# A change to a kernel

A Trainium2 kernel in raw Bass. Each change is traced through the code before it is run; then its result is given, and at the end why.

## The inputs

From the reference program:

~~~python
kernel_name = 'mk_sandwich_d2_jaxref_r8_517e64'
~~~

The reference program's inputs, by name, type and shape:

~~~text
L0_attn_x: float32 [4, 1024, 128]
L0_attn_Wq: float32 [128, 128]
L0_attn_bq: float32 [128]
L0_attn_Wk: float32 [128, 128]
L0_attn_bk: float32 [128]
L0_attn_Wv: float32 [128, 128]
L0_attn_bv: float32 [128]
L0_attn_Wo: float32 [128, 128]
L0_attn_bo: float32 [128]
L0_ffn_Wg: float32 [16, 128]
L0_ffn_W1: float32 [16, 128, 128]
L0_ffn_W2: float32 [16, 64, 128]
L0_ffn_Ws1: float32 [128, 256]
L0_ffn_Ws2: float32 [128, 128]
L1_attn_norm_w: float32 [128]
L1_attn_skip_w: float32 [256, 128]
L1_attn_in_w: float32 [256, 128]
L1_attn_conv_w: float32 [256, 1, 4]
L1_attn_conv_b: float32 [256]
L1_attn_Wd1: float32 [64, 256]
L1_attn_Wd2_w: float32 [256, 64]
L1_attn_Wd2_b: float32 [256]
L1_attn_WB: float32 [16, 256]
L1_attn_WC: float32 [16, 256]
L1_attn_A_log: float32 [256, 16]
L1_attn_W_D: float32 [256]
L1_attn_out_w: float32 [128, 256]
L1_ffn_gate_w: float32 [8, 128]
L1_ffn_w1: float32 [8, 341, 128]
L1_ffn_w2: float32 [8, 341, 128]
L1_ffn_w3: float32 [8, 128, 341]
~~~

## The kernel

This version passes the check below. Parts that the changes do not touch are left out, as marked.

~~~python
from contextlib import ExitStack
import concourse.bass as bass
from concourse import mybir
ALU = mybir.AluOpType
ACT = mybir.ActivationFunctionType
F32 = mybir.dt.float32
BF16 = mybir.dt.bfloat16
F32R = mybir.dt.float32r
AX_X = mybir.AxisListType.X
P = 128
TILES = 32
BATCHES = 4
TB = 8
GT = 4
GROUPS = 8
GW = GT * P
EPS = 1e-5
HEADS, HD = 16, 8
E0, H0 = 16, 64
PAIRS = E0 // 2
BLK0 = PAIRS + 1
E1, H1 = 8, 341
NCH = 3
BLK1 = E1 * NCH
BLKS, EXPERTS, ROWS = (BLK0, BLK1), (E0, E1), (PAIRS, E1)
ROUTING = 20
PIECE = 3
N = 16
DD = 64
TAPS = 4
ARENA = 30794
def wait(eng, sem, value):
    if isinstance(value, int) and value <= 0:
        return
    eng.wait_ge(sem, value)
def wait_alone(eng, carrier, *pairs):
    for sem, value in pairs:
        wait(eng, sem, value)
    carrier()
def pipeline(eng, slots, peel, emit, longest=2):
    for b in range(peel):
        emit(b, lambda s, lag, b=b: b * slots + s >= lag)
    with eng.Fori(peel, BATCHES) as b:
        emit(b, lambda s, lag: True)
    emit(BATCHES, lambda s, lag: s < lag)
    if longest > slots:
        emit(BATCHES + 1, lambda s, lag: s + slots < lag)
def program(nc, A, out, stages=4):
    with ExitStack() as ctx:
        def sb(name, shape, dt=F32):
            return ctx.enter_context(nc.sbuf_tensor(name, shape, dt))
        def sem(name):
            return ctx.enter_context(nc.semaphore(name))
        X = sb("X", [P, TILES, P])
        MV = sb("MV", [P, TILES, 2])
        RS = sb("RS", [P, TILES])
# ... lines 57 to 97 left out
        one = sb("one", [P, 2])
# ... lines 99 to 103 left out
        def in_place(*tensors):
            with ExitStack() as scope:
                return [scope.enter_context(nc.sbuf_tensor(*t)) for t in tensors]
# ... lines 107 to 127 left out
        BUF = (moe_buffers(0), moe_buffers(1))
        used = [0]
        def carve(*shape):
            n = 1
            for d in shape:
                n *= d
            ap = arena[:, used[0]:used[0] + n]
            used[0] += n
            assert used[0] <= ARENA, used[0]
            names = "abcde"[:len(shape)]
            if len(shape) == 1:
                return ap
            return ap.rearrange("p (" + " ".join(names) + ") -> p " + " ".join(names),
                                **{names[k]: shape[k] for k in range(1, len(shape))})
# ... lines 142 to 166 left out
        mdx = carve(2, 2, GW)
        mbc = carve(GW)
        mparts = carve(GW).bitcast(BF16).rearrange("p (q t) -> p q t", q=2)
        mBs = carve(4, GW)
        mdB = carve(4, 2, GW)
# ... lines 172 to 176 left out
        PS = ctx.enter_context(nc.psum_tensor("PS", [P, 8, 512], F32))
        def bank(k, n=512, p=P):
            return PS[0:p, k, 0:n]
        def bank_tiles(k, w=P):
            return PS[:, k, 0:GT * w].rearrange("p (t w) -> p t w", w=w)
# ... lines 182 to 188 left out
        ATT = {n: sem(f"a_{n}") for n in (
# ... lines 190 to 192 left out
        F = [{n: sem(f"f{m}_{n}") for n in (
# ... lines 194 to 199 left out
        MAM = {n: sem(f"m_{n}") for n in (
            "scale_step", "ln_ready", "ln_transposed", "lnT_copied", "in_proj_ready", "in_proj_copied",
            "carry_ready", "conv_step", "skip_ready", "skip_silu_ready", "x_silu_ready", "d1_ready", "d1_copied",
            "bc_ready", "bc_copied", "bc_rest_ready", "bc_part_ready", "d2_ready", "d2_copied", "abs_ready", "exp_ready", "one_plus_exp_ready",
            "log_ready", "correction_ready", "delta_partly_ready", "delta_ready", "delta_x_ready", "b_spread",
            "b_copied", "c_spread", "delta_x_b_ready", "decay_ready", "half_scanned", "state_c_ready",
            "state_added", "gated_ready", "diagonal_ready", "out_proj_ready", "residual_ready", "a_ready", "state_kept")}
        EPN = 4
        def group(T, g):
            return T[:, bass.ds(GT * g, GT)]
        def xt(i):
            return X[:, bass.ds(i, 1), :].rearrange("p a d -> p (a d)")
        def mean(i):
            return MV[:, bass.ds(i, 1), 0:1].rearrange("p a c -> p (a c)")
        def wide(ap, n):
            return ap.rearrange("p (t o) -> p t o", o=1).to_broadcast([P, GT, n])
        carriers = [0, 0]
        def pool_carrier():
            k = carriers[0] = (carriers[0] + 1) % 8
            nc.gpsimd.tensor_tensor(carried[:, k:k + 1], one[:, 0:1], one[:, 0:1], ALU.mult)
        def dve_carrier():
            k = carriers[1] = (carriers[1] + 1) % 8
            nc.vector.memset(carried[:, 8 + k:9 + k], 0.0)
        def pool_x_rstd(pool, st, g):
            n = GROUPS * st + g + 1
            wait(pool, x_stats, n)
            pool.tensor_tensor(vx[:, :], mvx[:, :, 1], eps[:, :], ALU.add).then_inc(vx_ok, 1)
            pool.tensor_copy(group(MV, g), mvx[:, :, :])
            wait_alone(pool, pool_carrier, (vx_ok, n))
            pool.tensor_tensor(group(RS, g), vx[:, :], mhalf[:, :], ALU.pow).then_inc(x_rstd, 1)
        def pool_y_rstd(pool, st, g):
            n = GROUPS * st + g + 1
            wait(pool, y_stats, n)
            pool.tensor_tensor(vy[:, :], mvy[:, :, 1], eps[:, :], ALU.add).then_inc(vy_ok, 1)
            wait(pool, vy_ok, n)
            pool.tensor_tensor(rsy[:, :], vy[:, :], mhalf[:, :], ALU.pow).then_inc(y_rstd, 1)
        def ep_count(st, g, c):
            per = EPN if st < stages - 1 else EPN - 1
            return EPN * GROUPS * st + per * g + c
        def stage_begins(eng, st):
            if st:
                eng.wait_ge(ep, ep_count(st - 1, GROUPS, 0))
        def dve_y_stats(dve, st, g, par):
            wait(dve, ys_ok, GROUPS * st + g + 1)
            wait(dve, y_stats, GROUPS * st + g)
            for t in range(GT):
                i = dve.bn_stats(bny[:, t, :], ys[:, par, t, :])
            i.then_inc(ep, 1)
            wait_alone(dve, dve_carrier, (ep, ep_count(st, g, 1)))
            for t in range(GT):
                i = dve.bn_aggr(mvy[:, t, :], bny[:, t, :])
            i.then_inc(y_stats, 1)
        def dve_x_update(dve, st, g, par):
            wait(dve, y_rstd, GROUPS * st + g + 1)
            for t in range(GT):
                i = dve.tensor_scalar(tmp[:, t, :], ys[:, par, t, :], mvy[:, t, 0:1], rsy[:, t:t + 1],
                                      ALU.subtract, ALU.mult)
            i.then_inc(ep, 1)
            wait(dve, ep, ep_count(st, g, 2))
            dve.tensor_tensor(group(X, g), group(X, g), tmp[:, :, :], ALU.add).then_inc(ep, 1)
        def dve_new_stats(dve, st, g):
            if st < stages - 1:
                dve_x_stats(dve, g, ep, ep_count(st, g, 4), GROUPS * (st + 1) + g, (ep, ep_count(st, g, 3)))
        def dve_x_stats(dve, g, s, n, rstd_before, *before):
            wait_alone(dve, dve_carrier, (x_stats, rstd_before), *before)
            for t in range(GT):
                i = dve.bn_stats(bnx[:, t, :], xt(GT * g + t))
            i.then_inc(s, 1)
            wait_alone(dve, dve_carrier, (s, n), (x_rstd, rstd_before))
            for t in range(GT):
                i = dve.bn_aggr(mvx[:, t, :], bnx[:, t, :])
            i.then_inc(x_stats, 1)
        def dve_ln(dve, dst, i):
            return dve.tensor_scalar(dst, xt(i), mean(i), RS[:, bass.ds(i, 1)], ALU.subtract, ALU.mult)
        consts = (
            (("ident", ident), ("wqkv", wqkv), ("bqkv", bqkv), ("tri", tri), ("heads", heads), ("wo", wo), ("bo", bo)),
            (("rev", rev), ("wg0", wg0), ("pickm", pickm), ("wm0", wm0)),
            (("nw", nw), ("wskip", wskip), ("win", win), ("cb", cb), ("wd2", wd2), ("bd2", bd2), ("wdd", wdd),
             ("taps", taps), ("wd1", wd1), ("wbc", wbc), ("pick", pick), ("alog", alog), ("wout", wout)),
            (("wg1", wg1), ("wm1", wm1)),
        )
        def const_wait(eng, st):
            eng.wait_ge(s_c[st], 16 * len(consts[st]))
        def full(t):
            return t[tuple(slice(None) for _ in t.shape)]
        block = ctx.enter_context(nc.Block())
        @block.sync
        def _(sp):
            for b in range(BATCHES):
                sp.dma_start(X[:, TB * b:TB * b + TB, :], A["x"][b].rearrange("(t p) d -> p t d", p=P)).then_inc(s_x[b], 16)
                if b == 0:
                    for name, dst in consts[0]:
                        sp.dma_start(full(dst), A[name]).then_inc(s_c[0], 16)
            for st in range(1, 4):
                if st == 3:
                    sp.wait_ge(F[0]["low_weights_ready"], BLK0 // PIECE)
                for name, dst in consts[st]:
                    sp.dma_start(full(dst), A[name]).then_inc(s_c[st], 16)
            for g in range(GROUPS):
                sp.wait_ge(ep, ep_count(stages - 1, g, 3))
                sp.dma_start(out.rearrange("b (t p) d -> p (b t) d", p=P)[:, GT * g:GT * g + GT, :],
                             X[:, GT * g:GT * g + GT, :]).then_inc(s_out, 16)
            sp.wait_ge(s_out, 16 * GROUPS)
        @block.gpsimd
        def _(pool):
            pool.memset(ones[:, :], 1.0)
            pool.memset(eps[:, :], EPS)
            pool.memset(one[:, :], 1.0)
            pool.memset(mneg[:, :], -1.0)
            pool.memset(mhalf[:, :], -0.5).then_inc(pool_const, 1)
            pool.wait_ge(pool_const, 1)
            for g in range(2):
                pool_x_rstd(pool, 0, g)
            def attention(b, ok):
                for s in range(TB):
                    if ok(s, 1):
                        i, q = TB * b + s - 1, (s - 1) % 2
                        wait(pool, ATT["feature_ready"], i + 1)
                        wait(pool, ATT["v_copied"], i + 1)
                        wait(pool, ATT["kv_cumulated"], i - 1)
                        k4 = aphi[:, q, P:2 * P].rearrange("p (h o d) -> p h o d", h=HEADS, o=1)
                        v4 = av[:, q, :].rearrange("p (h e o) -> p h e o", h=HEADS, o=1)
                        shape = [P, HEADS, HD, HD]
                        pool.tensor_tensor(akv[:, q, :].rearrange("p (h e d) -> p h e d", e=HD, d=HD),
                                           k4.to_broadcast(shape), v4.to_broadcast(shape), ALU.mult).then_inc(ATT["kv_ready"], 1)
                    if ok(s, 4) and (s - 4) % GT == GT - 1:
                        g = (TB // GT) * b + (s - 4 - (GT - 1)) // GT
                        pool_y_rstd(pool, 0, g)
                    if ok(s, 6) and (s - 6) % GT == GT - 1 and stages > 1:
                        pool_x_rstd(pool, 1, (TB // GT) * b + (s - 6 - (GT - 1)) // GT)
                    if isinstance(b, int) and b == 0 and s < GROUPS - 2:
                        pool_x_rstd(pool, 0, s + 2)
            pipeline(pool, TB, 1, attention)
            def mamba_scales(g):
                step, rs, out3 = MAM["scale_step"], group(RS, g), [group(mr[:, i], g) for i in range(3)]
                neg = mneg[:, 0:1].to_broadcast([P, GT])
                wait_alone(pool, pool_carrier, (x_rstd, GROUPS * 2 + g + 1), (step, 8 * g))
                pool.tensor_tensor(mt[:, 0], rs, rs, ALU.mult).then_inc(step, 1)
                wait_alone(pool, pool_carrier, (step, 8 * g + 1))
                pool.tensor_tensor(mt[:, 1], mt[:, 0], group(MV, g)[:, :, 1], ALU.mult).then_inc(step, 1)
                wait(pool, step, 8 * g + 2)
                pool.tensor_tensor(mt[:, 2], mt[:, 1], eps[:, :], ALU.add).then_inc(step, 1)
                wait(pool, step, 8 * g + 3)
                pool.tensor_tensor(mt[:, 3], mt[:, 2], mhalf[:, :], ALU.pow).then_inc(step, 1)
                wait_alone(pool, pool_carrier, (step, 8 * g + 4))
                pool.tensor_tensor(out3[0], mt[:, 3], rs, ALU.mult).then_inc(step, 1)
                pool.tensor_tensor(mt[:, 4], group(MV, g)[:, :, 0], neg, ALU.mult).then_inc(step, 1)
                wait_alone(pool, pool_carrier, (step, 8 * g + 6))
                pool.tensor_tensor(out3[1], mt[:, 4], out3[0], ALU.mult).then_inc(step, 1)
                pool.tensor_tensor(out3[2], mt[:, 4], rs, ALU.mult).then_inc(step, 1)
            def moe(st, m):
                f, B, buf = F[m], BLKS[m], BUF[m]
                def emit(b, ok):
                    for s in range(2):
                        g = 2 * b + s
                        for k in range(B):
                            if ok(s, 1):
                                kk, par = B * (g - 1) + k, (B * (s - 1) + k) % 2
                                wait(pool, f["product_ready"], kk + 1)
                                wait(pool, f["low_ready"], kk - 1)
                                j = k if m == 0 else k // NCH
                                if j < ROWS[m]:
                                    wait(pool, f["row_copied"], ROWS[m] * (g - 1) + j + 1)
                                    w = buf["cwB"][:, j % 2, :]
                                else:
                                    w = one[:, 0:1].to_broadcast([P, GW])
                                pool.tensor_tensor(buf["weighted"][:, par, :], buf["product"][:, par, :], w,
                                                   ALU.mult).then_inc(f["weighted_ready"], 1)
                            if ok(s, 0) and k == 3:
                                wait(pool, f["lnT_copied"], g + 1)
                                wait(pool, f["up_gate_ready"], B * (g - 1))
                                pool.tensor_tensor(buf["z"][:, s % 2, 1, :], buf["zf"][:, :],
                                                   buf["z"][:, s % 2, 0, :].bitcast(F32), ALU.subtract).then_inc(f["low_ln_ready"], 1)
                            if ok(s, 2) and k == 6:
                                pool_y_rstd(pool, st, g - 2)
                            if ok(s, 3) and k == 1 and st < stages - 1:
                                pool_x_rstd(pool, st + 1, g - 3)
                            if ok(s, 3) and k == 3 and st == 1 and stages > 2:
                                mamba_scales(g - 3)
                stage_begins(pool, st)
                pipeline(pool, 2, 2, emit, longest=3)
            def mamba_prep(s, g, n):
                if n == 1:
                    wait_alone(pool, pool_carrier, (MAM["conv_step"], 6 * g))
                    if s == 0:
                        pool.memset(mxin[:, :, 0:TAPS - 1], 0.0).then_inc(MAM["carry_ready"], 1)
                    else:
                        pool.tensor_copy(mxin[:, :, 0:TAPS - 1], mxin[:, :, GW:GW + TAPS - 1]).then_inc(MAM["carry_ready"], 1)
                if n == 13:
                    wait(pool, MAM["delta_ready"], g + 1)
                    pool.tensor_tensor(mdx[:, s % 2], mdl[:, s % 2], mxs[:, s % 2], ALU.mult).then_inc(MAM["delta_x_ready"], 1)
            def pool_dB(g, par, n):
                kk = N * g + n
                if n == 0:
                    wait(pool, MAM["delta_x_ready"], g + 1)
                wait(pool, MAM["b_copied"], kk + 1)
                wait(pool, MAM["half_scanned"], 2 * (kk - 3))
                pool.tensor_tensor(mdB[:, n % 4], mdx[:, par],
                                   mBs[:, n % 4, :].rearrange("p (o t) -> p o t", o=1).to_broadcast([P, 2, GW]),
                                   ALU.mult).then_inc(MAM["delta_x_b_ready"], 1)
            def keep_state(b, n):
                wait(pool, MAM["half_scanned"], 2 * (N * 2 * b + n + 1))
                pool.tensor_tensor(mhc[:, n, :], mh[:, n % 2, :, GW - 1], one[:, :], ALU.mult).then_inc(MAM["state_kept"], 1)
            def mamba_post(s, g, n):
                if n == 7:
                    pool_y_rstd(pool, 2, g)
                if n == 11 and stages > 3:
                    pool_x_rstd(pool, 3, g)
            def mamba(b, ok):
                for s in range(2):
                    g = 2 * b + s
                    for n in range(N):
                        if ok(s, 2):
                            mamba_post(s, g - 2, n)
                        if s == 1 and ok(s, 1) and n > 0:
                            keep_state(b, n - 1)
                        if ok(s, 1) and n < N - 2:
                            pool_dB(g - 1, (s - 1) % 2, n + 2)
                        if ok(s, 0):
                            mamba_prep(s, g, n)
                            if n >= N - 2:
                                pool_dB(g, s % 2, n - (N - 2))
                    if s == 1 and ok(s, 1):
                        keep_state(b, N - 1)
            if stages > 1:
                moe(1, 0)
            if stages > 2:
                stage_begins(pool, 2)
                pool.wait_ge(MAM["a_ready"], 1)
                pool.tensor_scalar(aneg[:, :, :], aneg[:, :, :], -1.0, None, ALU.mult).then_inc(MAM["a_ready"], 1)
                pipeline(pool, 2, 2, mamba)
            if stages > 3:
                moe(3, 1)
        @block.scalar
        def _(act):
            def attention(b, ok):
                for s in range(TB):
                    q = s % 2
                    i = TB * b + s
                    if ok(s, 0):
                        wait(act, ATT["ln_transposed"], i + 1)
                        wait(act, ATT["v_ready"], i - 1)
                        act.activation(azT[:, q, :], bank(0, P), ACT.Copy).then_inc(ATT["lnT_copied"], 1)
                    if ok(s, 1):
                        wait(act, ATT["q_transposed"], i)
                        wait(act, ATT["state_added"], i - 2)
                        act.activation(aqT[:, 1 - q, :], bank(2, P), ACT.Copy).then_inc(ATT["qT_copied"], 1)
                    if ok(s, 3):
                        wait(act, ATT["o_transposed"], i - 2)
                        wait(act, ATT["y_ready"], i - 4)
                        act.activation(aoT[:, 1 - q, :], bank(0, P), ACT.Copy).then_inc(ATT["oT_copied"], 1)
                    if ok(s, 0):
                        wait(act, ATT["v_ready"], i + 1)
                        wait(act, ATT["kv_ready"], i - 1)
                        act.activation(av[:, q, :], bank(2, P), ACT.Copy).then_inc(ATT["v_copied"], 1)
                        wait(act, ATT["min_ready"], i + 1)
                        wait(act, ATT["feature_ready"], i - 1)
                        act.activation(aex[:, q, :], amn[:, q, :], ACT.Exp).then_inc(ATT["exp_ready"], 1)
                    if ok(s, 3) and (s - 3) % GT == GT - 1:
                        g = (TB // GT) * b + (s - 3 - (GT - 1)) // GT
                        wait(act, ATT["y_ready"], i - 2)
                        wait(act, ep, ep_count(0, g - 1, 2))
                        act.activation(ys[:, ((s - 3) // GT) % 2], bank_tiles(7), ACT.Copy).then_inc(ys_ok, 1)
            pipeline(act, TB, 1, attention)
            def moe(st, m):
                f, B, R, buf = F[m], BLKS[m], ROWS[m], BUF[m]
                def copy_weights(g, par):
                    wait(act, f["weights_transposed"], g + 1)
                    wait(act, f["row_ready"], R * (g - 1))
                    act.activation(buf["cwT"][0:96, par, :], bank(1, GW, 96), ACT.Copy).then_inc(f["weights_copied"], 1)
                def copy_row(g, k, j):
                    wait(act, f["row_ready"], R * g + j + 1)
                    wait(act, f["weighted_ready"], B * g + k - 1 if m == 0 else B * g + k - NCH)
                    act.activation(buf["cwB"][:, j % 2, :], bank(6), ACT.Copy).then_inc(f["row_copied"], 1)
                def prep(s, g, k):
                    if k == 1:
                        wait(act, f["ln_transposed"], g + 1)
                        wait(act, f["logits_ready"], g)
                        wait(act, f["low_ln_ready"], g)
                        wait(act, f["up_gate_ready"], B * (g - 1))
                        act.activation(buf["zf"][:, :], bank(0), ACT.Copy)
                        act.activation(buf["z"][:, s % 2, 0, :], bank(0), ACT.Copy).then_inc(f["lnT_copied"], 1)
                    if k == (3, 5)[m]:
                        E = EXPERTS[m]
                        wait(act, f["logits_shifted"], g + 1)
                        act.activation(buf["ex"][:, :, 0:E], buf["l"][:, :, 0:E], ACT.Exp).then_inc(f["exp_ready"], 1)
                    if m == 1 and k == 15:
                        copy_weights(g, s % 2)
                def post(s, g, k):
                    if k == 3:
                        wait(act, f["block_added"], B * (g + 1))
                        wait(act, f["y_transposed"], g)
                        act.activation(buf["yT"][:, :], bank(7), ACT.Copy).then_inc(f["yT_copied"], 1)
                    if k == 5:
                        wait(act, f["y_transposed"], g + 1)
                        wait(act, ep, ep_count(st, g - 2, 2))
                        act.activation(ys[:, s % 2], bank_tiles(0), ACT.Copy).then_inc(ys_ok, 1)
                def high(kk, par, at):
                    wait(act, f["weighted_ready"], kk + 1)
                    wait(act, f["block_added"], kk - 2)
                    act.activation(buf["a"][:, at, 0, :], buf["weighted"][:, par, :], ACT.Copy).then_inc(f["high_ready"], 1)
                def emit(b, ok):
                    for s in range(2):
                        g = 2 * b + s
                        for k in range(B):
                            kk, par = B * (g - 1) + k, (B * (s - 1) + k) % 2
                            if ok(s, 2) and k == 3:
                                post(s, g - 2, k)
                            if m == 0 and ok(s, 1) and k == 1:
                                copy_row(g - 1, 0, 0)
                            if ok(s, 1):
                                j = k if m == 0 else k // NCH
                                wait(act, f["up_gate_ready"], kk + 1)
                                wait(act, f["product_ready"], kk - 1)
# ... lines 514 to 518 left out
                            if ok(s, 1) and k == 0:
                                if m == 0:
                                    copy_weights(g - 1, (s - 1) % 2)
                                else:
                                    copy_row(g - 1, 0, 0)
                            if ok(s, 0):
# ... lines 525 to 533 left out
            def mamba_decay(g, par, n):
                for h in range(2):
                    wait(act, MAM["delta_ready"], g + 1)
                    wait(act, MAM["half_scanned"], 2 * (N * g + n) - 7 + h)
                    act.activation(mdec[:, n % 4, h, :], mdl[:, par, h, :], ACT.Exp,
                                   scale=aneg[:, h, n:n + 1]).then_inc(MAM["decay_ready"], 1)
            def act_norm(dst, i, bias, scale):
                scales = mr[:, scale, bass.ds(i, 1)] if scale is not None else RS[:, bass.ds(i, 1)]
                return act.activation(dst, xt(i), ACT.Identity, bias=mr[:, bias, bass.ds(i, 1)], scale=scales)
            def mamba_post(s, g, n):
                if n == 2:
                    wait(act, ep, ep_count(2, g - 1, 2))
                    for t in range(GT):
                        i = act_norm(ys[:, s % 2, t, :], GT * g + t, 2, None)
                    i.then_inc(MAM["residual_ready"], 1)
            def mamba_B(g, n):
                kk = N * g + n
                wait(act, MAM["b_spread"], kk + 1)
                wait(act, MAM["delta_x_b_ready"], kk - 3)
                act.activation(mBs[:, n % 4, :], bank(3 + 2 * (n % 2)), ACT.Copy).then_inc(MAM["b_copied"], 1)
            def mamba_prep(s, g, n):
# ... lines 555 to 579 left out
                if n == 8:
# ... lines 581 to 583 left out
                    wait(act, MAM["bc_ready"], g + 1)
                    wait(act, MAM["bc_part_ready"], 2 * g)
                    wait(act, MAM["state_c_ready"], N * (g - 1))
                    act.activation(mbc[:, :], bank(6), ACT.Copy)
                    act.activation(mparts[:, s % 2, :], bank(6), ACT.Copy).then_inc(MAM["bc_copied"], 1)
                if n == 10:
                    wait(act, MAM["delta_ready"], g)
# ... lines 591 to 593 left out
                if n in (10, 12):
                    c, low = (0, 64) if n == 10 else (1, 96)
                    wait(act, MAM["bc_rest_ready"], 2 * g + c + 1)
                    act.activation(mparts[low:P, s % 2, :], mbc[low:P, :], ACT.Copy).then_inc(MAM["bc_part_ready"], 1)
                if n == 10:
                    wait(act, MAM["d2_copied"], 2 * g + 2)
# ... lines 600 to 606 left out
            def mamba(b, ok):
                for s in range(2):
                    g = 2 * b + s
                    for n in range(N):
                        if ok(s, 1):
                            if n < N - 3:
                                mamba_B(g - 1, n + 3)
                            for k in (0, 1, 2) if n == 0 else (n + 2,) if n + 2 < N else ():
                                mamba_decay(g - 1, (s - 1) % 2, k)
                        if ok(s, 2):
# ... lines 617 to 633 left out
        def _(dve):
            def dve_first_stats(g):
                dve.wait_ge(s_x[g // 2], 16)
                dve_x_stats(dve, g, ATT["x_read"], g + 1, g)
            dve_first_stats(0)
            dve_first_stats(1)
            def attention(b, ok):
                for s in range(TB):
# ... lines 642 to 655 left out
                    if ok(s, 2):
# ... lines 657 to 669 left out
                        if s == 2:
                            dve.tensor_copy(ao[:, q, :], ared).then_inc(ATT["o_ready"], 1)
                        else:
                            dve.tensor_tensor(ao[:, q, :], bank(6, P), ared, ALU.add).then_inc(ATT["o_ready"], 1)
                    if ok(s, 0):
# ... lines 675 to 683 left out
                        dve_x_update(dve, 0, g, ((s - 5) // GT) % 2)
                    if ok(s, 6) and (s - 6) % GT == GT - 1:
                        dve_new_stats(dve, 0, (TB // GT) * b + (s - 6 - (GT - 1)) // GT)
                    if isinstance(b, int) and b == 0 and s < GROUPS - 2:
                        dve_first_stats(s + 2)
            const_wait(dve, 0)
            pipeline(dve, TB, 1, attention)
            def routing(m, s, g, part):
                f, E, R, buf = F[m], EXPERTS[m], ROUTING, BUF[m]
                def v(ap):
                    return ap[:, :, 0:E]
                def cwp(i):
                    return buf["cwp"][:, :, 32 * i:32 * i + E]
                lv, ex, p, eq, l2, cw, rest = (v(buf[n]) for n in ("l", "ex", "p", "eq", "l2", "cw", "rest"))
                oh = [buf["oh"][:, j, :, 0:E] for j in range(2)]
                r_m, r_s, r_rs = buf["m"][:, :], buf["s"][:, :], buf["rs"][:, :]
                rank = rev[:, E0 - E:E0].rearrange("p (o e) -> p o e", o=1).to_broadcast([P, GT, E])
                sel = p if m == 0 else lv
                c = [(0, 0, (9, 6)[m], (14, 11)[m])[part]]
                def step(i):
                    i.then_inc(f["routing_step"], 1)
                    c[0] += 1
                    wait(dve, f["routing_step"], R * g + c[0])
                def largest(sel, j):
                    step(dve.tensor_reduce(r_m, sel, AX_X, ALU.max))
                    step(dve.tensor_tensor(eq, sel, wide(r_m, E), ALU.is_ge))
                    step(dve.tensor_tensor(eq, eq, rank, ALU.mult))
                    step(dve.tensor_reduce(r_m, eq, AX_X, ALU.max))
                    step(dve.tensor_tensor(oh[j], rank, wide(r_m, E), ALU.is_equal))
                if part == 0:
                    wait(dve, f["logits_ready"], g + 1)
                    wait(dve, f["weights_ready"], g)
                    dve.tensor_reduce(r_m, bank_tiles(1, E), AX_X, ALU.max).then_inc(f["maximum_ready"], 1)
                    wait(dve, f["maximum_ready"], g + 1)
                    dve.tensor_tensor(lv, bank_tiles(1, E), wide(r_m, E), ALU.subtract).then_inc(f["logits_shifted"], 1)
                if part == 1:
                    wait(dve, f["exp_ready"], g + 1)
                    if m == 0:
                        step(dve.tensor_reduce(r_s, ex, AX_X, ALU.add))
                        step(dve.reciprocal(r_rs, r_s))
                        step(dve.tensor_tensor(p, ex, wide(r_rs, E), ALU.mult))
                    largest(sel, 0)
                    step(dve.scalar_tensor_tensor(l2, oh[0], -1e30, sel, ALU.mult, ALU.add))
                if part == 2:
                    largest(l2, 1)
                if part == 3:
                    step(dve.tensor_tensor(eq, oh[0], oh[1], ALU.add))
                    if m == 0:
                        step(dve.tensor_tensor(cw, eq, p, ALU.mult))
                    else:
                        step(dve.tensor_tensor(eq, eq, ex, ALU.mult))
                        step(dve.tensor_reduce(r_s, eq, AX_X, ALU.add))
                        step(dve.reciprocal(r_rs, r_s))
                        step(dve.tensor_tensor(cw, eq, wide(r_rs, E), ALU.mult))
                    wait(dve, f["weights_transposed"], g)
                    step(dve.tensor_copy(cwp(0), cw))
                    step(dve.tensor_tensor(rest, cw, cwp(0), ALU.subtract))
                    step(dve.tensor_copy(cwp(1), rest))
                    step(dve.tensor_tensor(rest, rest, cwp(1), ALU.subtract))
                    dve.tensor_copy(cwp(2), rest).then_inc(f["weights_ready"], 1)
                    assert c[0] == R
            def moe(st, m):
                f, B, buf = F[m], BLKS[m], BUF[m]
                part_at = ({2: 0, 4: 1, 5: 2, 7: 3}, {3: 0, 7: 1, 9: 2, 11: 3})[m]
                def low(kk, par, at):
                    wait(dve, f["high_ready"], kk + 1)
                    wait(dve, f["block_added"], kk - 2)
                    dve.tensor_tensor(buf["a"][:, at, 1, :], buf["weighted"][:, par, :],
                                      buf["a"][:, at, 0, :].bitcast(F32), ALU.subtract).then_inc(f["low_ready"], 1)
                def emit(b, ok):
                    for s in range(2):
                        g = 2 * b + s
                        for k in range(B):
                            kk, par = B * (g - 1) + k, (B * (s - 1) + k) % 2
                            if ok(s, 0) and k == 0:
                                wait(dve, x_rstd, GROUPS * st + g + 1)
                                wait(dve, f["ln_transposed"], g)
                                for t in range(GT):
                                    i = dve_ln(dve, zs[:, t, :], GT * g + t)
                                i.then_inc(f["ln_ready"], 1)
                            if ok(s, 1):
                                wait(dve, f["silu_ready"], kk + 1)
                                wait(dve, f["weighted_ready"], kk - 1)
                                dve.tensor_tensor(buf["product"][:, par, :], bank(2 + par), buf["silu"][:, par, :],
                                                  ALU.mult).then_inc(f["product_ready"], 1)
                            if ok(s, 1) and k > 0 or ok(s, 2) and k == 0:
                                low(kk - 1, 1 - par, (k - 1) % 3)
                            if ok(s, 0) and k in part_at:
                                routing(m, s, g, part_at[k])
                            if ok(s, 2) and k == 6:
                                dve_y_stats(dve, st, g - 2, s % 2)
                            if ok(s, 3) and k == 0:
                                dve_x_update(dve, st, g - 3, (s - 1) % 2)
                            if ok(s, 3) and k == 1:
                                dve_new_stats(dve, st, g - 3)
                stage_begins(dve, st)
                const_wait(dve, st)
                dve.memset(buf["cwp"][:, :, :], 0.0)
                if m == 0:
                    dve.tensor_copy(pickmb[:, :], pickm[:, :])
                    dve.tensor_copy(identb[:, :], ident[:, :])
                    dve.tensor_copy(buf["wide"][:, :, :],
                                    pickm[:, :].rearrange("p (e u) -> p e u", u=1).to_broadcast([P, E0, H0]))
                dve.memset(carried[:, 15:16], 0.0).then_inc(f["constants_ready"], 1)
                dve.wait_ge(f["constants_ready"], 1)
                for c in range(B // PIECE):
                    piece = slice(PIECE * c, PIECE * c + PIECE)
                    dve.wait_ge(f["high_weights_ready"], c + 1)
                    dve.tensor_tensor(buf["w"][:, 1, piece], wm[m][:, piece], buf["w"][:, 0, piece].bitcast(F32),
                                      ALU.subtract).then_inc(f["low_weights_ready"], 1)
                pipeline(dve, 2, 2, emit, longest=3)
            def mamba_prep(s, g, n):
                if n in (4, 5):
                    h = n - 4
                    wait(dve, MAM["in_proj_copied"], 2 * g + h + 1)
                    for k in range(TAPS - 1):
                        dve.scalar_tensor_tensor(mu[:, h, :], mxin[:, h, k:k + GW], taps[:, h, k:k + 1], mu[:, h, :],
                                                 ALU.mult, ALU.add).then_inc(MAM["conv_step"], 1)
                        if k < TAPS - 2:
                            wait(dve, MAM["conv_step"], 6 * g + 3 * h + k + 1)
                if n in (9, 11):
                    c, low = (0, 64) if n == 9 else (1, 96)
                    wait(dve, MAM["bc_copied"], g + 1)
                    if n == 11:
                        wait(dve, MAM["bc_part_ready"], 2 * g + 1)
                    dve.tensor_tensor(mbc[low:P, :], mbc[low:P, :], mparts[low:P, s % 2, :], ALU.subtract)\
                       .then_inc(MAM["bc_rest_ready"], 1)
                if n == 11:
                    wait(dve, MAM["one_plus_exp_ready"], g + 1)
                    dve.scalar_tensor_tensor(mq[:, :, :], mw[:, :, :], -1.0, mab[:, :, :], ALU.add, ALU.subtract)\
                       .then_inc(MAM["correction_ready"], 1)
                if n == 12:
                    wait(dve, MAM["log_ready"], g + 1)
                    dve.scalar_tensor_tensor(mxb[:, :, :], mxb[:, :, :], 0.0, PS[:, 6:8, :], ALU.max, ALU.add)\
                       .then_inc(MAM["delta_partly_ready"], 1)
                    wait(dve, MAM["delta_partly_ready"], g + 1)
                    wait(dve, MAM["correction_ready"], g + 1)
                    wait(dve, MAM["decay_ready"], 2 * N * (g - 1))
                    dve.tensor_tensor(mdl[:, s % 2], mxb[:, :, :], mq[:, :, :], ALU.subtract).then_inc(MAM["delta_ready"], 1)
            def mamba_post(s, g, n):
                if n == 0:
                    wait(dve, MAM["state_added"], N * g + N)
                    wait(dve, MAM["out_proj_ready"], g)
                    dve.tensor_tensor(myg[:, :, :], PS[:, 0:2, :], msk[:, s % 2], ALU.mult).then_inc(MAM["gated_ready"], 1)
                if n == 3:
                    wait(dve, MAM["residual_ready"], g + 1)
                    wait(dve, MAM["out_proj_ready"], g + 1)
                    dve.tensor_tensor(ys[:, s % 2], bank_tiles(7), ys[:, s % 2], ALU.add).then_inc(ys_ok, 1)
                if n == 6:
                    dve_y_stats(dve, 2, g, s % 2)
                if n == 8:
                    dve_x_update(dve, 2, g, s % 2)
                if n == 10:
                    dve_new_stats(dve, 2, g)
            def mamba(b, ok):
                for s in range(2):
                    g = 2 * b + s
                    for n in range(N):
                        if ok(s, 1):
                            kk = N * (g - 1) + n
                            wait(dve, MAM["delta_x_b_ready"], kk + 1)
                            wait(dve, MAM["state_c_ready"], kk - 1)
                            if s == 1:
                                wait(dve, MAM["state_kept"], N * b + n - 1)
                            elif n == 0:
                                wait(dve, MAM["state_kept"], N * b)
                            for h in range(2):
                                wait(dve, MAM["decay_ready"], 2 * kk + h + 1)
                                first = 0.0 if s == 1 else mhc[:, n, h:h + 1]
                                dve.tensor_tensor_scan(mh[:, n % 2, h, :], mdec[:, n % 4, h, :], mdB[:, n % 4, h, :], first,
                                                       ALU.mult, ALU.add).then_inc(MAM["half_scanned"], 1)
                            wait(dve, MAM["half_scanned"], 2 * kk + 2)
                            wait(dve, MAM["c_spread"], kk + 1)
                            wait(dve, MAM["state_added"], kk - 1)
                            dve.tensor_tensor(mP[:, n % 2], mh[:, n % 2],
                                              bank(2 + 2 * (n % 2)).rearrange("p (o t) -> p o t", o=1).to_broadcast([P, 2, GW]),
                                              ALU.mult).then_inc(MAM["state_c_ready"], 1)
                        if ok(s, 2):
                            mamba_post(s, g - 2, n)
                        if ok(s, 0):
                            mamba_prep(s, g, n)
            if stages > 1:
                moe(1, 0)
            if stages > 2:
                stage_begins(dve, 2)
                const_wait(dve, 2)
                for h in range(2):
                    i = dve.tensor_scalar(diag[:, h, :], ident[:, :], wdd[:, h:h + 1], None, ALU.mult)
                i.then_inc(MAM["diagonal_ready"], 1)
                pipeline(dve, 2, 2, mamba)
            if stages > 3:
                moe(3, 1)
        @block.tensor
        def _(pe):
            mm = pe.matmul
            def attention(b, ok):
                for s in range(TB):
                    q = s % 2
                    if ok(s, 2):
                        i = TB * b + s - 2
                        wait(pe, ATT["kv_ready"], i + 1)
                        wait(pe, ATT["product_ready"], i)
                        for c in range(2):
                            r = mm(bank(3 + c), tri[:, :], akv[:, q, 512 * c:512 * c + 512], start=True, stop=True)
                        r.then_inc(ATT["kv_cumulated"], 1)
                        if s != 2:
                            wait(pe, ATT["qT_copied"], i + 1)
                            wait(pe, ATT["state_masked"], i)
                            wait(pe, ATT["o_ready"], i)
                            mm(bank(6, P), aqT[:, q, :], asm, start=True, stop=True)
                        wait(pe, ATT["state_masked"], i)
                        mm(bank(5, P), aphi[:, q, P:2 * P], av[:, q, :], start=(s == 2), stop=True,
                           skip_group_check=True).then_inc(ATT["state_added"], 1)
                    if ok(s, 0):
                        i = TB * b + s
                        wait(pe, ATT["ln_ready"], i + 1)
                        wait(pe, ATT["lnT_copied"], i)
                        wait(pe, ATT["oT_copied"], i - 3)
                        pe.transpose(bank(0, P), az[:, q, :], ident[:, :]).then_inc(ATT["ln_transposed"], 1)
                    if ok(s, 1):
                        i = TB * b + s - 1
                        wait(pe, ATT["feature_ready"], i + 1)
                        wait(pe, ATT["v_copied"], i + 1)
                        pe.transpose(bank(2, P), aphi[:, 1 - q, 0:P], ident[:, :]).then_inc(ATT["q_transposed"], 1)
                    if ok(s, 3):
                        i = TB * b + s - 3
                        wait(pe, ATT["o_ready"], i + 1)
                        wait(pe, ATT["lnT_copied"], i + 4 if not isinstance(b, int) or b < BATCHES else TILES)
                        pe.transpose(bank(0, P), ao[:, 1 - q, :], ident[:, :]).then_inc(ATT["o_transposed"], 1)
                    if ok(s, 0):
                        i = TB * b + s
                        wait(pe, ATT["lnT_copied"], i + 1)
                        wait(pe, ATT["feature_ready"], i)
                        mm(bank(1, 2 * P), ones[0:1, :], bqkv[0:1, 0:2 * P], start=True, stop=False)
                        mm(bank(1, 2 * P), azT[:, q, :], wqkv[:, 0:2 * P], start=False, stop=True).then_inc(ATT["qk_ready"], 1)
                        wait(pe, ATT["qT_copied"], i)
                        mm(bank(2, P), ones[0:1, :], bqkv[0:1, 2 * P:3 * P], start=True, stop=False)
                        mm(bank(2, P), azT[:, q, :], wqkv[:, 2 * P:3 * P], start=False, stop=True).then_inc(ATT["v_ready"], 1)
                    if ok(s, 3):
                        i = TB * b + s - 3
                        t = (s - 3) % GT
                        wait(pe, ATT["oT_copied"], i + 1)
                        if t == 0:
                            g = (TB // GT) * b + (s - 3) // GT
                            wait(pe, ys_ok, g)
                        o = PS[:, 7, t * P:t * P + P]
                        mm(o, ones[0:1, :], bo[0:1, :], start=True, stop=False)
# ... lines 931 to 934 left out
            def transpose_zs(f, g, k):
                wait(pe, f["ln_ready"], g + 1)
                wait(pe, f["lnT_copied"], g)
                for t in range(GT):
                    r = pe.transpose(PS[:, k, t * P:t * P + P], zs[:, t, :], ident[:, :])
                r.then_inc(f["ln_transposed"], 1)
            def split_product(out, w, x, start, stop):
                mm(out, w[:, 0], x[:, 0], start=start, stop=False)
                mm(out, w[:, 1], x[:, 0], start=False, stop=False)
                return mm(out, w[:, 0], x[:, 1], start=False, stop=stop)
            def moe(st, m):
                f, B, R, buf = F[m], BLKS[m], ROWS[m], BUF[m]
                def transpose_weights(g):
                    wait(pe, f["weights_ready"], g + 1)
                    for t in range(GT):
                        r = mm(PS[0:96, 1, t * P:t * P + P], buf["cwp"][:, t, :], identb[:, :], start=True, stop=True)
                    r.then_inc(f["weights_transposed"], 1)
                def spread_weights(s, g, j):
                    if j == 0:
                        wait(pe, f["weights_copied"], g + 1)
                    wait(pe, f["row_copied"], R * g + j)
                    if m == 0:
                        w = buf["wide"][0:96, 2 * j:2 * j + 2, :].rearrange("p e u -> p (e u)")
                    else:
                        w = pickmb[0:96, j:j + 1].to_broadcast([96, P])
                    mm(bank(6), w, buf["cwT"][0:96, (s - 1) % 2, :], start=True, stop=True).then_inc(f["row_ready"], 1)
# ... lines 961 to 974 left out
                def post(s, g, k, prep):
                    if k == 4:
                        wait(pe, f["yT_copied"], g + 1)
                        wait(pe, f["lnT_copied"], g + 3 if prep else GROUPS)
                        for t in range(GT):
                            r = pe.transpose(PS[:, 0, t * P:t * P + P], buf["yT"][:, t * P:t * P + P], ident[:, :])
                        r.then_inc(f["y_transposed"], 1)
                def down(kk, k, g):
                    wait(pe, f["low_ready"], kk + 1)
                    if k == 0:
                        wait(pe, f["yT_copied"], g)
                    split_product(bank(7), buf["w"][:, :, k, 2, :], buf["a"][:, k % 3],
                                  start=(k == 0), stop=(k == B - 1)).then_inc(f["block_added"], 1)
                def emit(b, ok):
                    for s in range(2):
                        g = 2 * b + s
                        for k in range(B):
                            kk, par = B * (g - 1) + k, (B * (s - 1) + k) % 2
                            if ok(s, 1):
                                j = k if m == 0 else k // NCH
                                if k == 0:
                                    wait(pe, f["low_ln_ready"], g)
# ... lines 997 to 1011 left out
                            if ok(s, 1) and k == 0:
                                if m == 0:
                                    transpose_weights(g - 1)
                                else:
                                    spread_weights(s, g - 1, 0)
                            if ok(s, 0):
# ... lines 1018 to 1024 left out
            def row(k, par, j):
                return mm(bank(k), pickb[:, j:j + 1].to_broadcast([P, P]), mparts[:, par, :], start=True, stop=True)
            def mamba_B(g, par, n):
                kk = N * g + n
                if n == 0:
                    wait(pe, MAM["bc_part_ready"], 2 * g + 2)
                wait(pe, MAM["b_copied"], kk - 1)
                row(3 + 2 * (n % 2), par, n).then_inc(MAM["b_spread"], 1)
            def mamba_C(g, par, n):
                kk = N * g + n
                wait(pe, MAM["state_c_ready"], kk - 1)
                row(2 + 2 * (n % 2), par, N + n).then_inc(MAM["c_spread"], 1)
            def add_state(g, par, n):
                kk = N * g + n
                wait(pe, MAM["state_c_ready"], kk + 1)
                if n == 0:
                    wait(pe, MAM["gated_ready"], g)
                    for h in range(2):
                        mm(bank(h), diag[:, h, :], mxs[:, par, h, :], start=True, stop=False)
                for h in range(2):
                    r = mm(bank(h), ident[:, :], mP[:, n % 2, h, :], start=False, stop=(n == N - 1))
                r.then_inc(MAM["state_added"], 1)
            def mamba_prep(s, g, n):
# ... lines 1048 to 1070 left out
                if n == 9:
                    wait(pe, MAM["d1_copied"], g + 1)
                    wait(pe, MAM["bc_copied"], g + 1)
                    for h in range(2):
                        mm(bank(6 + h), wd2[:, h * P:h * P + P], md1[0:DD, :], start=True, stop=True).then_inc(MAM["d2_ready"], 1)
            def mamba_post(s, g, n, prep):
                if n == 2:
                    wait(pe, MAM["gated_ready"], g + 1)
                    wait(pe, MAM["delta_partly_ready"], g + 2 if prep else GROUPS)
                    for t in range(GT):
                        for h in range(2):
                            r = mm(PS[:, 7, t * P:t * P + P], myg[:, h, t * P:t * P + P], wout[:, h, :],
                                   start=(h == 0), stop=(h == 1))
                    r.then_inc(MAM["out_proj_ready"], 1)
# ... lines 1085 to 1115 left out
STAGES = 4
def kernel(**inputs):
# ... lines 1118 to 1123 left out
    def halves(w):
        return c(w.reshape(2, P, -1).transpose(1, 0, 2))
    def blocks(w1, shared):
        pairs = w1.reshape(PAIRS, 2, P, H0).transpose(2, 0, 1, 3).reshape(P, PAIRS, P)
        return np.concatenate([pairs, shared[:, None, :]], axis=1)
# ... lines 1129 to 1166 left out
    aps = {n: nc.dram_tensor("in_" + n, v.shape, mb.dt.from_np(v.dtype), kind="ExternalInput").ap()
           for n, v in arrays.items()}
    out = nc.dram_tensor("out_x", a["L0_attn_x"].shape, mb.dt.float32, kind="ExternalOutput").ap()
# ... lines 1170 to 1173 left out
~~~

## The check

Each version is built for the chip and then run in the instruction-level simulator with its race detector on. The run must end, and the outputs must be finite and agree with the reference within bounds. A version can fail by a data race, a semaphore race, a deadlock, NaN or inf, wrong values, a read of memory that it has not written, or a refusal by the build. The simulator fills memory that was never written with NaN and refuses most reads of bytes that still belong to an earlier tile. The race detector takes semaphore waits and drains, with what follows from them, as order. Queue order serves between TensorE's matmuls and transposes, except in the row-tile case below; on another engine it does not order a compute instruction's write after an earlier compute instruction's read, whatever the distance. It also counts as data races, when nothing orders them, two engines on one PSUM bank and 32-partition quadrant, reads included; two matmuls from different row tiles of one tiling mode into one bank and quadrant; and two Pool instructions in which different Q7 cores both read or both write the same 16 partitions, the cores being counted from each operand's start partition. A wait on an engine's compute instruction covers its earlier compute instructions. Most reads of SBUF or PSUM bytes last written under another tensor's name are refused, padding included.

## Change 1, to the kernel above

~~~diff
--- before.py
+++ after.py
@@ -385,6 +385,12 @@
                         pool.memset(mxin[:, :, 0:TAPS - 1], 0.0).then_inc(MAM["carry_ready"], 1)
                     else:
                         pool.tensor_copy(mxin[:, :, 0:TAPS - 1], mxin[:, :, GW:GW + TAPS - 1]).then_inc(MAM["carry_ready"], 1)
+                if n in (9, 11):
+                    wait(pool, MAM["bc_copied"], g + 1)
+                    if n == 11:
+                        wait(pool, MAM["bc_part_ready"], 2 * g + 1)
+                    pool.tensor_tensor(mbc[:, :], mbc[:, :], mparts[:, s % 2, :], ALU.subtract)\
+                       .then_inc(MAM["bc_rest_ready"], 1)
                 if n == 13:
                     wait(pool, MAM["delta_ready"], g + 1)
                     pool.tensor_tensor(mdx[:, s % 2], mdl[:, s % 2], mxs[:, s % 2], ALU.mult).then_inc(MAM["delta_x_ready"], 1)
@@ -801,13 +807,6 @@
                                                  ALU.mult, ALU.add).then_inc(MAM["conv_step"], 1)
                         if k < TAPS - 2:
                             wait(dve, MAM["conv_step"], 6 * g + 3 * h + k + 1)
-                if n in (9, 11):
-                    c, low = (0, 64) if n == 9 else (1, 96)
-                    wait(dve, MAM["bc_copied"], g + 1)
-                    if n == 11:
-                        wait(dve, MAM["bc_part_ready"], 2 * g + 1)
-                    dve.tensor_tensor(mbc[low:P, :], mbc[low:P, :], mparts[low:P, s % 2, :], ALU.subtract)\
-                       .then_inc(MAM["bc_rest_ready"], 1)
                 if n == 11:
                     wait(dve, MAM["one_plus_exp_ready"], g + 1)
                     dve.scalar_tensor_tensor(mq[:, :, :], mw[:, :, :], -1.0, mab[:, :, :], ALU.add, ALU.subtract)\
~~~

### Trace

1. Hunk one adds to Pool's `mamba_prep`, at n = 9 and 11, waits on `bc_copied` and `bc_part_ready`, then `tensor_tensor(mbc[:, :], mbc[:, :], mparts[:, s % 2, :], ALU.subtract)` with an increment of `bc_rest_ready`. Hunk two removes the Vector version, which worked on `mbc[low:P]` with low 64 at n = 9 and 96 at n = 11. Engine and partition range both change. No allocation changes.

2. What the block computes. ScalarE at n = 8 copies bank 6 (call it v) to `mbc` in fp32 and to `mparts[:, s % 2, :]` in bf16: part0 = bf16(v) on all partitions. The removed n = 9 form made `mbc[64:P] = v - part0`. ScalarE at n = 10 writes `mparts[64:P] = bf16(mbc[64:P])`, the second part. The removed n = 11 form made `mbc[96:P]` the remainder minus the second part, and ScalarE at n = 12 writes `mparts[96:P]`, the third part.

3. Does the full range alter the values used? After n = 9, partitions 64 to 127 hold v - part0, as before. At n = 11, partitions 96 to 127 hold r1 - part1, as before. Partitions 64 to 95 become r1 - part1, and 0 to 63 become v - 2·part0. Apart from the subtractions themselves, the printed readers of `mbc` are ScalarE's copies from low up: `mbc[low:P, :]` at 64 (n = 10) and 96 (n = 12). Partitions 64 to 95 are read at n = 10, before the second subtraction rewrites them, and 0 to 63 are never read there. The matmul operand is `mparts`, not `mbc`. Values agree on every byte that is consumed.

4. Do the extra partitions hold written data? The n = 8 activations write `mbc[:, :]` and `mparts[:, s % 2, :]` whole, so every added byte is defined. A finite v gives a finite difference.

5. Legality. `mbc` is fp32 [P, GW]; `mparts[:, s % 2, :]` is bf16 [P, GW]. Both lie in SBUF, which Pool can reach; no PSUM operand occurs. The mixed dtypes were used by the removed instruction too, and Pool's ordinary elementwise path computes in fp32 per the Trainium skill's GPSIMD page. Pool already takes a bitcast input in `moe`. Start partition is 0 throughout.

6. Ordering at n = 9, group g. `bc_copied` >= g + 1 covers the second activation and, by completion of an earlier ScalarE instruction, the first. The write of `mbc` follows the ScalarE write through that wait. Earlier readers of `mbc`, n = 10 and 12 of the previous group, are earlier on ScalarE and so covered too.

7. Ordering at n = 11. Pool waits for `bc_part_ready` >= 2g + 1, the n = 10 copy. That copy waited on `bc_rest_ready` >= 2g + 1, the Pool n = 9 subtraction, so n = 9's write of `mbc` is ordered before n = 11's read and write, over all eight cores. ScalarE's n = 10 write touches `mparts[64:P]` and precedes the Pool read through the same wait.

8. Next question: does the wider read of `mparts` collide with later writers? ScalarE at n = 12 writes `mparts[96:P]` after `bc_rest_ready` >= 2g + 2, the n = 11 completion. The next write of that slot is group g + 2's n = 8, later on ScalarE. TensorE readers of `mparts` are readers only. The next `mbc` write, group g + 1 n = 8, waits for `bc_part_ready` >= 2(g + 1), the n = 12 copy, which is itself behind n = 11. The wider write is therefore covered as well.

9. Cross-core conflicts on Pool. Both inputs and the output start at partition 0 with 128 partitions, so core k keeps to 16k to 16k + 15. Neighbours such as `pool_dB` use the full range from 0 likewise. A [64:P] form would have assigned cores differently, but the new form avoids it.

10. Deadlock. At s, n = 9, Pool first issues `pool_dB(g - 1, ..., 11)`, needing `b_copied` for n = 11 and `half_scanned` 2(kk - 3), i.e. state 8 scanned, reached in the same trip. Then `bc_copied` comes from ScalarE's n = 8. ScalarE at n = 10 first runs `mamba_B(g - 1, 13)`, needing `delta_x_b_ready` through state 10 there: wait value kk - 3 with kk = 16(g - 1) + 13, i.e. states up to 9, issued by Pool at n = 7. Pool's n = 9 subtraction needs only ScalarE n = 8, whose `mamba_B` 11 needs state 7, issued at n = 5.

11. Pool n = 11 waits for ScalarE n = 10, whose printed `delta_ready` >= g is the previous group. The decay for state 12 waits on `half_scanned` of state 8 or so, and those scans need dB through 8. DVE n = 11 now waits on `one_plus_exp_ready`, from left-out ScalarE lines; DVE no longer waits on Pool there. DVE n = 12 needs `log_ready`; Pool n = 13 needs `delta_ready`, after it issued dB 15. The scan at DVE n = 12 needs dB 12, issued at Pool n = 10. No cycle appears. The prologue, with `ok(s, 1)` false at g = 0, only shortens the waits.

12. Lost DVE order. Removed waits on `bc_copied` may have carried order for DVE's later work; `mq`, `mxb` and `mdl` keep `one_plus_exp_ready`, `log_ready`, `correction_ready`. ScalarE's log follows its n = 8, and bank 6 is read by DVE after `log_ready`. Some `mamba_prep` lines are left out and are not guessed at.

13. Forecast: a pass. The riskiest access is Pool's full-width rewrite of `mbc` at n = 11, closed by `wait(pool, MAM["bc_part_ready"], 2 * g + 1)` and by ScalarE reading only `mbc[low:P, :]`.

Verdict before the run: it passes the check (chance of passing: 87 in 100).

### Result

The version passed the check.

## Why change 1 passed

A near version failed with a data race:

~~~text
RaceCondition: Serialization hazard (Pool instruction with Q7 core 0 reading SBUF partitions 96-111 then Pool instruction with Q7 core 6 reading SBUF partitions 96-111): the earlier instruction is Pool instruction #352 and engine Pool is only synchronized with Pool instructions through #351 when the current instruction issues; two Q7 cores both reading, or both writing, the same 16 SBUF partitions at the same time can corrupt data and hang the Pool engine (seen on trn2 hardware). Make the Pool engine wait for the earlier instruction's completion before it issues the current one.
Earlier instruction:
[cut]
~~~

From that version to this one:

~~~diff
--- before.py
+++ after.py
@@ -387,9 +387,8 @@
                         pool.tensor_copy(mxin[:, :, 0:TAPS - 1], mxin[:, :, GW:GW + TAPS - 1]).then_inc(MAM["carry_ready"], 1)
                 if n in (9, 11):
-                    c, low = (0, 64) if n == 9 else (1, 96)
                     wait(pool, MAM["bc_copied"], g + 1)
                     if n == 11:
                         wait(pool, MAM["bc_part_ready"], 2 * g + 1)
-                    pool.tensor_tensor(mbc[low:P, :], mbc[low:P, :], mparts[low:P, s % 2, :], ALU.subtract)\
+                    pool.tensor_tensor(mbc[:, :], mbc[:, :], mparts[:, s % 2, :], ALU.subtract)\
                        .then_inc(MAM["bc_rest_ready"], 1)
                 if n == 13:
~~~

The place to break was the partition range of the subtraction moved to Pool. The rule behind the message decides the case: two Pool instructions in which different Q7 cores both read, or both write, the same 16 partitions must be ordered by a completion wait or an explicit drain, with cores counted from the operand's start partition.

In the near version, `mbc[low:P, :]` starts at 96 at n = 11, so core 0 serves partitions 96-111. A neighbouring Pool instruction that starts at partition 0, such as the `tensor_tensor` of `pool_dB`, has core 6 there. That fits the message's "Q7 core 0 reading SBUF partitions 96-111 then Pool instruction with Q7 core 6"; the earlier instruction is the n = 11 subtraction, the only Pool instruction printed that starts at 96. The message cuts the later one off. In group 0, where `ok(s, 1)` is false and no `pool_dB` comes at n = 12, the next Pool instruction is the `mdx` product at n = 13; where s is 1, `keep_state` comes before `pool_dB`. Pool was synchronized only through #351, so #352 was not waited for.

`mbc[:, :], mbc[:, :], mparts[:, s % 2, :]` starts every operand at 0, so core k keeps 16k to 16k+15 as its neighbours do.

The widening changes no value that the printed lines use: after n = 8 ScalarE reads only `mbc[low:P, :]`, and partitions 64-95 are read at n = 10, before n = 11 rewrites them. `wait(pool, MAM["bc_part_ready"], 2 * g + 1)` orders that rewrite after the read.

On a chip. No chip run of this version is shown, and a pass in the simulator leaves that open.

The trace in hindsight. The forecast was right. Step 9 decided it: start 0 keeps each core on its own partitions, and "A [64:P] form would have assigned cores differently" names the near version's fault; the message shows the start-96 form. Steps 3, 7 and 8 close the widened range.

Step 10 is false in "`delta_x_b_ready` through state 10": with kk = 16(g - 1) + 13, the wait for kk - 3 increments needs states 0 to 9, as the step then says, and `pool_dB(g - 1, (s - 1) % 2, n + 2)` issues state 9 at n = 7. It is also false in "state 8 scanned" for `pool_dB` 11: with kk = 16(g - 1) + 11, `half_scanned` at 2(kk - 3) needs states 0 to 7. Where s is 1 Pool does not issue that `pool_dB` first: `keep_state(b, 8)` comes before it, and that one does need state 8.

Step 11 is false in "DVE no longer waits on Pool there": the removed waits were on ScalarE's `bc_copied` and `bc_part_ready`, and DVE's scan at n = 11 still waits on Pool's `delta_x_b_ready`.

Steps 11 and 12 lean on left-out ScalarE lines; the pass settles the deadlock doubt in the simulator.

To carry over. When an elementwise instruction moves to Pool, compare the start partition of each operand with those of its Pool neighbours: a shifted start gives partitions to other Q7 cores and, where both instructions read or both write the same 16 partitions, needs a completion wait or an explicit drain. If the range is widened to start 0 instead, check that nobody still needs the extra bytes.
